# A change to a kernel

A Trainium2 kernel in raw Bass. Each change is traced through the code before it is run; then its result is given, and at the end why.

## The inputs

From the reference program:

~~~python
kernel_name = 'mk_adj_ffn_d1_adj_r2_c6b4ce'
_drawn_inputs = setup_inputs
def setup_inputs(seed: int=0):
    np.random.seed(seed)
    _w = jnp.asarray
    def _rec_inputs():
        import jax
        import jax.numpy as jnp
        _gk = jax.random.key(seed)
        x = -0.0002928 + 1 * jax.random.normal(jax.random.fold_in(_gk, 1), (32, 256, 128), jnp.float32)
        _a = jax.random.bernoulli(jax.random.fold_in(_gk, 2), 0.03125, (32, 256, 256))
        _a = jnp.logical_or(_a, jnp.swapaxes(_a, -1, -2))
        _a = jnp.logical_or(_a, jnp.eye(256, dtype=bool))
        _af = _a.astype(jnp.float32)
        adj = _af
        return (x, adj)
    x, adj = _rec_inputs()
    def _L0_gnn_setup():
        import jax, jax.numpy as jnp
        import numpy as np
        B, N, D_IN, D_OUT = (16, 512, 128, 128)
        NEG_INF = -9000000000000000.0
        LRELU_SLOPE = 0.2
        key = jax.random.key(seed)
        k1, k2, k3, k4 = jax.random.split(key, 4)
        x = jax.random.normal(k1, (B, N, D_IN), dtype=jnp.float32)
        adj_matrix = jax.random.randint(k2, (B, N, N), 0, 2).astype(jnp.float32)
        w_lim = float(np.sqrt(6.0 / (D_IN + D_OUT)))
        a_lim = float(np.sqrt(6.0 / (2 * D_OUT + 1)))
        W = jax.random.uniform(k3, (D_IN, D_OUT), minval=-w_lim, maxval=w_lim, dtype=jnp.float32)
        a = jax.random.uniform(k4, (2 * D_OUT, 1), minval=-a_lim, maxval=a_lim, dtype=jnp.float32)
        return {'x': x, 'adj_matrix': adj_matrix, 'W': W, 'a': a}
    _L0_gnn_all = _L0_gnn_setup()
    _L0_gnn_in = {k: v for k, v in _L0_gnn_all.items() if k in ('W', 'a')}
    del _L0_gnn_all
    def _L0_ffn_setup():
        import jax, jax.numpy as jnp
        import numpy as np
        TOP_K = 2
        key = jax.random.key(seed)
        ks = jax.random.split(key, 4)
        B, L, D, H, E = (8, 2048, 128, 512, 8)
        s = 0.02
        return {'x': jax.random.normal(ks[0], (B, L, D), jnp.float32), 'Wg': jax.random.normal(ks[1], (D, E), jnp.float32) * s, 'bg': jnp.zeros((E,), jnp.float32), 'W1': jax.random.normal(ks[2], (E, D, H), jnp.float32) * s, 'b1': jnp.zeros((E, H), jnp.float32), 'W2': jax.random.normal(ks[3], (E, H, D), jnp.float32) * s, 'b2': jnp.zeros((E, D), jnp.float32)}
    _L0_ffn_all = _L0_ffn_setup()
    _L0_ffn_in = {k: v for k, v in _L0_ffn_all.items() if k in ('Wg', 'bg', 'W1', 'b1', 'W2', 'b2')}
    del _L0_ffn_all
    return {'x': x, 'adj': adj, 'L0_gnn_W': _L0_gnn_in['W'], 'L0_gnn_a': _L0_gnn_in['a'], 'L0_ffn_Wg': _L0_ffn_in['Wg'], 'L0_ffn_bg': _L0_ffn_in['bg'], 'L0_ffn_W1': _L0_ffn_in['W1'], 'L0_ffn_b1': _L0_ffn_in['b1'], 'L0_ffn_W2': _L0_ffn_in['W2'], 'L0_ffn_b2': _L0_ffn_in['b2']}
def setup_inputs(seed=0):
    import zlib
    import numpy as np
    out = dict(_drawn_inputs(seed))
    spreads = {'L0_ffn_bg': (0.0, 0.1), 'L0_ffn_b1': (0.0, 0.494), 'L0_ffn_b2': (0.0, 0.1)}
    factors = {}
    for name, (base, spread) in spreads.items():
        noise = np.random.default_rng([zlib.crc32(name.encode()), seed]).standard_normal(out[name].shape)
        drawn = base * np.exp(spread * noise) if base else spread * noise
        out[name] = jnp.asarray(drawn.astype(out[name].dtype))
    for name, factor in factors.items():
        out[name] = (out[name] * factor).astype(out[name].dtype)
    return out
~~~

## The kernel

This version passes the check below. Parts that the changes do not touch are left out, as marked.

~~~python
from contextlib import ExitStack
import concourse.bass as bass
from concourse import mybir
F32 = mybir.dt.float32
F32R = mybir.dt.float32r
BF16 = mybir.dt.bfloat16
I32 = mybir.dt.int32
U32 = mybir.dt.uint32
ALU = mybir.AluOpType
ACT = mybir.ActivationFunctionType
AX = mybir.AxisListType
P = 128
G, N, D = 32, 256, 128
T = N // P
E, H, K = 8, 512, 2
C = H // P
TOK = G * N
TILES = TOK // P
ROW = D + 2
STRIDE = TOK + P
SLOTS = TOK * K // P + E
PAD_ROWS = (E) * P
XS_ROWS = E * STRIDE + PAD_ROWS
SKIP = TOK * K
NEG = -9000000000000000.0
SLOPE = 0.2
EPS = 1e-5
RB = 4
RING = 8
CH = 8
NCH = TILES // CH
SEMAPHORES = """
    consts_made ident_zero weights_in ffn_weights_in wt_ps wt_sb wa_ps wa_sb wrep_ready
    ln1_stats ln2_stats moments_ready log_ready root_ready newton1 newton2 rstd_ready
    shift_ready xhat_ready xhat_t_ps xhat_t_sb h_ps dst_ps h_sb dst_sb relu_sb
    mask_ready e_max negmax_ready p_ready rinv_ready p_t_ps p_t_sb attn_ps
    x1_ready rows_ready
    xn_t_ps xn_t_sb logits_ps logits_sb top_ready index_ready picks_ready gap_ready gap_exp
    gate_den gate_first gates_ready onehot_ready sel_ready count_ps pos_ready posmask_ready
    slots_ready base_ready dest_ready dest_moved base_init dest_init
    w1_hi w2_hi w1_lo w2_lo
    cnt_ready over_ready ntile_ready ntri_ready cumend_ready comp_ready eid_ready span_ready
    spanmul_ready rowsum_ready tab_f tab_ready pads_done dummy_done
    xt_ps xt_hi xt_lo up_ps biased gelu_done gt_ps gt_hi gt_lo down_ps y_half y_full y_scaled
    first_add second_add stored passed_pool passed_dve
""".split()
def build(nc, x, adj, W, a, Wg, bg, W1, b1, W2, b2, out):
    xs = nc.dram_tensor("routed_rows", (XS_ROWS, ROW), F32, kind="Internal").ap()
    ytok = nc.dram_tensor("expert_out", (K * TOK, D), F32, kind="Internal").ap()
    x_tiles = x.rearrange("g (t p) d -> p (g t) d", p=P)
    out_tiles = out.rearrange("g (t p) d -> p (g t) d", p=P)
    adj_tiles = adj.rearrange("g (t p) j -> g p t j", p=P)
    y_tiles = ytok.rearrange("(k n p) d -> k p n d", k=K, p=P)
    with ExitStack() as ctx:
        def sb(name, shape, dt=F32):
            return ctx.enter_context(nc.sbuf_tensor(name, shape, dt))
        s = {n: ctx.enter_context(nc.semaphore(n)) for n in SEMAPHORES}
        x_in = [ctx.enter_context(nc.semaphore(f"x_in{i}")) for i in range(2)]
        adj_in = [ctx.enter_context(nc.semaphore(f"adj_in{i}")) for i in range(2)]
        rows_sent = [ctx.enter_context(nc.semaphore(f"rows_sent{i}")) for i in range(RB)]
        tile_in = [ctx.enter_context(nc.semaphore(f"tile_in{i}")) for i in range(RING)]
        tile_out = [ctx.enter_context(nc.semaphore(f"tile_out{i}")) for i in range(RING)]
        y_in = [ctx.enter_context(nc.semaphore(f"y_in{i}")) for i in range(4)]
        bank = [ctx.enter_context(nc.psum_tensor(f"bank{i}", [P, 512], F32)) for i in range(8)]
        X = sb("X", [P, TILES, D])
        ident = sb("ident", [P, P])
        ident16 = sb("ident16", [P, P], BF16)
        tri = sb("tri", [P, P], BF16)
        ones = sb("ones", [P, P], BF16)
        iota_e = sb("iota_e", [P, E])
        Waug = sb("Waug", [P, D + 2])
        Wsb = sb("Wsb", [P, D])
        WT = sb("WT", [P, P])
        a_sb = sb("a_sb", [P, 2])
        wa2 = sb("wa2", [P, P])
        Wg_sb = sb("Wg_sb", [P, E])
        bg_rep = sb("bg_rep", [P, E])
        b1_rep = sb("b1_rep", [P, E, H])
        b2_rep = sb("b2_rep", [P, E, D])
# ... lines 80 to 82 left out
        W2hl = sb("W2hl", [P, E * C, 2, D], F32R)
        W1s = Wstage[:, 0, :]
        W2s = Wstage[:, 1, :].rearrange("p (b d) -> p b d", d=D)
        adj_sb = sb("adj_sb", [P, 2, T, N])
        stat = sb("stat", [P, 2, 2, T, 6])
# ... lines 88 to 135 left out
        def part(*shape):
            n = 1
            for d in shape:
                n *= d
            taken[0] += n
            names = "abc"[:len(shape)]
            return spare[:, taken[0] - n:taken[0]].rearrange(
                f"p ({' '.join(names)}) -> p {' '.join(names)}", **dict(zip(names, shape)))
# ... lines 144 to 156 left out
        def ready(eng, name, g):
            eng.wait_ge(s[name], g + 1)
        def freed(eng, name, g, depth=2):
            if not isinstance(g, int) or g >= depth:
                eng.wait_ge(s[name], g + 1 - depth)
        def alone(eng):
            eng.sem_inc(s["passed_pool" if eng is nc.gpsimd else "passed_dve"], 1)
        def steps_of(eng, start, count, unroll, lag, step, before=None):
            before = before or (lambda i: None)
            for i in range(start):
                if i % unroll == 0:
                    before(i)
                step(i, i % unroll)
            with eng.Fori(start, count - unroll + 1, unroll) as i0:
                before(i0)
                for j in range(unroll):
                    step(i0 + j, j)
            for i in range(count, count + lag):
                if i % unroll == 0:
                    before(i)
                step(i, i % unroll)
        def read_experts(eng, experts, first):
            def read(i):
                lo, hi = first, RING - 1
                if isinstance(i, int):
                    lo, hi = max(lo, -i), min(hi, SLOTS - i)
                _, values = nc.values_load_multi_w_load_instructions(
                    eid_i[0:1, bass.ds(i + lo, hi - lo)], engines=[eng.engine], min_val=0, max_val=E - 1,
                    skip_runtime_bounds_check_because="the table is made as a minimum with E - 1")
                for q in range(lo, hi):
                    experts[q] = values[q - lo]
            return read
        def on(i, lag, count):
            return not isinstance(i, int) or 0 <= i - lag < count
        def norms(u):
            if not isinstance(u, int):
                return slice(0, 2)
            return slice(0 if u < G else 1, 2 if u >= 4 else 1)
        LAST = 8
        AHEAD = 1
        FIRST = 12
        block = ctx.enter_context(nc.Block())
        @block.sync
        def _(sp):
            def load_x(g, b):
                freed(sp, "ln1_stats", g)
                sp.dma_start(X[:, bass.ds(g * T, T), :], x_tiles[:, bass.ds(g * T, T), :]).then_inc(x_in[b], 16)
            def load_adj(g, b):
                freed(sp, "mask_ready", g)
                sp.dma_start(adj_sb[:, b, :, :], adj_tiles[bass.ds(g, 1)].rearrange("o p t j -> (o p) t j")
                             ).then_inc(adj_in[b], 16)
            load_x(0, 0)
            sp.dma_start(Wsb[:], W).then_inc(s["weights_in"], 16)
            sp.dma_start(a_sb[:], a.rearrange("(k o) x -> o (k x)", k=2), allow_slow_non_contiguous=True).then_inc(s["weights_in"], 16)
            load_x(1, 1)
            sp.dma_start(Wg_sb[:], Wg).then_inc(s["weights_in"], 16)
            sp.dma_start(bg_rep[:], bg.rearrange("(o e) -> o e", o=1).to_broadcast([P, E])).then_inc(s["weights_in"], 16)
            load_adj(0, 0)
            load_adj(1, 1)
            for g in range(2, AHEAD + 2):
                load_x(g, g % 2)
            sp.dma_start(W1s.rearrange("p (e h) -> p e h", e=E), W1.rearrange("e d h -> d e h")).then_inc(s["ffn_weights_in"], 16)
            sp.dma_start(W2s, W2.rearrange("e (c p) d -> p (e c) d", p=P)).then_inc(s["ffn_weights_in"], 16)
            sp.dma_start(b1_rep[:].rearrange("p e h -> p (e h)"),
                         b1.rearrange("(o e) h -> o (e h)", o=1).to_broadcast([P, E * H])).then_inc(s["ffn_weights_in"], 16)
            sp.dma_start(b2_rep[:].rearrange("p e h -> p (e h)"),
                         b2.rearrange("(o e) h -> o (e h)", o=1).to_broadcast([P, E * D])).then_inc(s["ffn_weights_in"], 16)
            whole = (G - AHEAD) // 2 * 2
            with sp.Fori(2, whole - 1, 2) as g0:
                for b in range(2):
                    load_adj(g0 + b, b)
                    load_x(g0 + b + AHEAD, (b + AHEAD) % 2)
            for g in range(whole, G):
                load_adj(g, g % 2)
                if g + AHEAD < G:
                    load_x(g + AHEAD, (g + AHEAD) % 2)
            sp.wait_ge(s["consts_made"], 1)
            for t in range(E):
                sp.dma_start(xs[E * STRIDE + t * P:E * STRIDE + (t + 1) * P, :], pad_rows[:]).then_inc(s["pads_done"], 16)
            sp.wait_ge(s["tab_ready"], 1)
            for e in range(E):
                r = sp.value_load(base_i[0:1, e:e + 1], min_val=0, max_val=E * STRIDE - P)
                sp.dma_start(xs[bass.ds(r, P), :], pad_rows[:]).then_inc(s["pads_done"], 16)
            sp.wait_ge(s["pads_done"], 16 * 2 * E)
            for b in range(RB):
                sp.wait_ge(rows_sent[b], 16 * T * K * G // RB)
            def load_tile(i, b):
                r = sp.value_load(row_i[0:1, bass.ds(i, 1)], min_val=0, max_val=XS_ROWS - P)
                if not isinstance(i, int) or i >= RING:
                    sp.wait_ge(tile_out[b], (i - b) * 2)
                sp.dma_start(xt[:, b, :], xs[bass.ds(r, P), :]).then_inc(tile_in[b], 16)
            steps_of(sp, RING, SLOTS, RING, 0, load_tile)
            for b in range(RING):
                sp.wait_ge(tile_out[b], 16 * SLOTS // RING)
# ... lines 251 to 267 left out
        def _(pool):
# ... lines 269 to 274 left out
            pool.memset(low8[:], 0.0)
            pool.memset(rows[:], 0.0).then_inc(s["ident_zero"], 1)
            pool.wait_ge(s["ident_zero"], 1)
            pool.affine_select(out=ident[:], in_=ident[:], compare_op=ALU.not_equal, fill=1.0, base=0,
                               pattern=[[-1, P]], channel_multiplier=1)
# ... lines 280 to 293 left out
            pool.iota(dest[:], pattern=[[P, T], [TOK, K]], base=0, channel_multiplier=1,
                      allow_small_or_imprecise_dtypes=True).then_inc(s["consts_made"], 1)
            def send_rows(g, b):
                if not isinstance(g, int) or g >= RB:
# ... lines 298 to 304 left out
                pool.tensor_tensor(W1lo[:, bass.ds(g * P, P)], W1s[:, bass.ds(g * P, P)],
                                   W1hi[:, bass.ds(g * P, P)].bitcast(F32), ALU.subtract).then_inc(s["w1_lo"], 1)
                ready(pool, "w2_hi", g)
                alone(pool)
                pool.tensor_tensor(W2hl[:, bass.ds(g, 1), 1, :].rearrange("p o d -> p (o d)"),
                                   W2s[:, bass.ds(g, 1), :].rearrange("p o d -> p (o d)"),
                                   W2hl[:, bass.ds(g, 1), 0, :].rearrange("p o d -> p (o d)").bitcast(F32),
                                   ALU.subtract).then_inc(s["w2_lo"], 1)
                ready(pool, "dest_ready", g)
                alone(pool)
                pool.tensor_scalar(dest[:], dest[:], float(N), None, ALU.add).then_inc(s["dest_moved"], 1)
                ready(pool, "slots_ready", g)
                alone(pool)
                for t in range(T):
                    for k in range(K):
                        pool.indirect_dma_start(xs, bass.IndirectOffsetOnAxis(ap=slot[:, b, t, k:k + 1], axis=0),
                                                rows[:, b, t, k, :], None).then_inc(rows_sent[b], 16)
            pool.wait_ge(s["consts_made"], 1)
            steps_of(pool, RB, G, RB, 0, send_rows)
            def send_tile(i, b):
                ready(pool, "y_scaled", i)
                alone(pool)
                pool.indirect_dma_start(ytok, bass.IndirectOffsetOnAxis(ap=xt[:, b, D + 1:D + 2].bitcast(I32), axis=0),
                                        ys[:, b, :], None, bounds_check=SKIP - 1, oob_is_err=False
                                        ).then_inc(tile_out[b], 16)
            steps_of(pool, RING, SLOTS, RING, 0, send_tile)
        @block.tensor
        def _(pe):
            pe.wait_ge(s["consts_made"], 1)
            pe.wait_ge(s["weights_in"], 64)
            nc.tensor.transpose(bank[0][:, 0:P], Wsb[:], ident[:]).then_inc(s["wt_ps"], 1)
            pe.wait_ge(s["wt_sb"], 1)
            nc.tensor.matmul(bank[1][:, 0:2], WT[:], a_sb[:], start=True, stop=True).then_inc(s["wa_ps"], 1)
            pe.wait_ge(s["wrep_ready"], 3)
            def transpose_xhat(g, b):
                ready(pe, "xhat_ready", g)
                freed(pe, "xhat_t_sb", g, 1)
                for t in range(T):
                    m = nc.tensor.transpose(bank[0][:, t * P:(t + 1) * P], xhat[:, b, t, :], ident[:])
                m.then_inc(s["xhat_t_ps"], 1)
            def project(g, b):
                ready(pe, "xhat_t_sb", g)
                freed(pe, "h_sb", g, 1)
                for t in range(T):
                    m = nc.tensor.matmul(bank[1][:, t * (D + 2):(t + 1) * (D + 2)], xhatT[:, b, t * P:(t + 1) * P],
                                         Waug[:], start=True, stop=True)
                m.then_inc(s["h_ps"], 1)
                ready(pe, "mask_ready", g)
                freed(pe, "relu_sb", g, 1)
                for t in range(T):
                    nc.tensor.matmul(bank[2][:, t * N:(t + 1) * N], wa2[:], xhatT[:, b, :], start=True, stop=False)
                    m = nc.tensor.matmul(bank[2][:, t * N:(t + 1) * N], ident16[:], mask[:, b, t, :],
                                         start=False, stop=True)
                m.then_inc(s["dst_ps"], 1)
            def transpose_p(g, b):
                ready(pe, "p_ready", g)
                freed(pe, "p_t_sb", g, 1)
                for j in range(T):
                    for t in range(T):
                        m = nc.tensor.transpose(bank[3][:, j * N + t * P:j * N + (t + 1) * P],
                                                p_sb[:, b, t, j * P:(j + 1) * P], ident[:])
                m.then_inc(s["p_t_ps"], 1)
            def attend(g, b):
                ready(pe, "p_t_sb", g)
                freed(pe, "x1_ready", g, 1)
                for t in range(T):
                    for j in range(T):
                        m = nc.tensor.matmul(bank[4][:, t * D:(t + 1) * D], pT[:, b, j, t * P:(t + 1) * P],
                                             h_sb[:, b, j, 0:D], start=(j == 0), stop=(j == T - 1))
                m.then_inc(s["attn_ps"], 1)
            def transpose_xn(g, b, rb):
                ready(pe, "rows_ready", g)
                freed(pe, "xn_t_sb", g, 1)
                for t in range(T):
                    m = nc.tensor.transpose(bank[5][:, t * P:(t + 1) * P], rows[:, rb, t, 0, 0:D], ident[:])
                m.then_inc(s["xn_t_ps"], 1)
            def gate(g, b):
                ready(pe, "xn_t_sb", g)
                freed(pe, "logits_sb", g, 1)
                for t in range(T):
                    m = nc.tensor.matmul(bank[6][:, t * E:(t + 1) * E], xnT[:, b, t * P:(t + 1) * P], Wg_sb[:],
                                         start=True, stop=True)
                m.then_inc(s["logits_ps"], 1)
            def count(g, b):
                ready(pe, "sel_ready", g)
                freed(pe, "base_ready", g, 1)
                c = bank[7]
                nc.tensor.matmul(c[:, 0:E], tri[:], sel[:, b, 0, :], start=True, stop=True)
                nc.tensor.matmul(c[:, E:2 * E], tri[:], sel[:, b, 1, :], start=True, stop=False)
                nc.tensor.matmul(c[:, E:2 * E], ones[:], sel[:, b, 0, :], start=False, stop=True)
                nc.tensor.matmul(c[:, 2 * E:3 * E], ones[:], sel[:, b, 0, :], start=True, stop=False)
                nc.tensor.matmul(c[:, 2 * E:3 * E], ones[:], sel[:, b, 1, :], start=False, stop=True
                                 ).then_inc(s["count_ps"], 1)
            def first_layer(i, j):
                b = j % 2
                if on(i, 2, G):
                    transpose_xhat(i - 2, b)
                if on(i, 4, G):
                    transpose_p(i - 4, b)
                if on(i, 6, G):
                    transpose_xn(i - 6, b, (j - 6) % RB)
                if on(i, 4, G):
                    attend(i - 4, b)
                if on(i, 7, G):
                    count(i - 7, 1 - b)
                if on(i, 6, G):
                    gate(i - 6, b)
                if on(i, 2, G):
                    project(i - 2, b)
            steps_of(pe, FIRST, G, RB, LAST, first_layer)
            pe.wait_ge(s["tab_ready"], 1)
            pe.wait_ge(s["base_ready"], G)
            pe.wait_ge(s["w1_lo"], G)
            pe.wait_ge(s["w2_lo"], G)
            def turn_x(i, b, r):
                pe.wait_ge(tile_in[r], (i - r) * 2 + 16)
                freed(pe, "xt_lo", i)
                nc.tensor.transpose(bank[b][:, 0:P], xt[:, r, 0:D], ident[:]).then_inc(s["xt_ps"], 1)
            def up(i, b, e):
                ready(pe, "xt_lo", i)
                freed(pe, "biased", i)
                hi, lo = W1hi[:, bass.ds(e * H, H)], W1lo[:, bass.ds(e * H, H)]
                o = bank[2 + b]
                nc.tensor.matmul(o[:], xTh[:, b, :], hi, start=True, stop=False)
                nc.tensor.matmul(o[:], xTh[:, b, :], lo, start=False, stop=False)
                nc.tensor.matmul(o[:], xTl[:, b, :], hi, start=False, stop=True).then_inc(s["up_ps"], 1)
            def turn_g(i, b):
                ready(pe, "gelu_done", i)
                freed(pe, "gt_lo", i)
                for c in range(C):
                    m = nc.tensor.transpose(bank[4 + b][:, c * P:(c + 1) * P], g_sb[:, b, c * P:(c + 1) * P], ident[:])
                m.then_inc(s["gt_ps"], 1)
# ... lines 437 to 449 left out
            def expert_step(i, j):
                b = j % 2
                if on(i, 0, SLOTS):
                    turn_x(i, b, j)
                if on(i, 1, SLOTS):
                    up(i - 1, 1 - b, experts[j - 1])
                if on(i, 2, SLOTS):
                    turn_g(i - 2, b)
                if on(i, 3, SLOTS):
                    down(i - 3, 1 - b, experts[j - 3])
# ... lines 460 to 462 left out
        def _(act):
            nc.scalar.preload_act_table_set("natural_log_exp_and_others")
            act.wait_ge(s["wt_ps"], 1)
            nc.scalar.activation(WT[:], bank[0][:, 0:P], ACT.Copy).then_inc(s["wt_sb"], 1)
            def roots(u, b, step):
                n = norms(u)
                if step == 0:
                    ready(act, "moments_ready", u)
                    nc.scalar.activation(root[:, b, 0, n, :], mean_var[:, b, n, :, 1], ACT.Ln, bias=eps_t[:, 0:1]
                                         ).then_inc(s["log_ready"], 1)
                else:
                    ready(act, "log_ready", u)
                    nc.scalar.activation(root[:, b, 1, n, :], root[:, b, 0, n, :], ACT.Exp, scale=-0.5
                                         ).then_inc(s["root_ready"], 1)
            def norm1(g, b):
                ready(act, "shift_ready", g)
                freed(act, "xhat_t_ps", g)
                for t in range(T):
                    m = nc.scalar.activation(xhat[:, b, t, :], X[:, bass.ds(g * T + t, 1), :].rearrange("p o d -> p (o d)"),
                                             ACT.Identity, bias=shift[:, b, t:t + 1], scale=root[:, b, 2, 0, t:t + 1])
                m.then_inc(s["xhat_ready"], 1)
            def take_scores(g, b, step):
                if step == 1:
                    ready(act, "h_sb", g)
                    freed(act, "p_ready", g)
                    for t in range(T):
                        m = nc.scalar.activation(relu_sb[:, b, t, :], bank[2][:, t * N:(t + 1) * N], ACT.Relu,
                                                 bias=h_sb[:, b, t, D:D + 1], scale=1.0 - SLOPE)
                    m.then_inc(s["relu_sb"], 1)
                    return
                ready(act, "h_ps", g)
                freed(act, "attn_ps", g)
                nc.scalar.activation(h_sb[:, b, :, :].rearrange("p t d -> p (t d)"), bank[1][:, 0:T * (D + 2)],
                                     ACT.Copy).then_inc(s["h_sb"], 1)
                ready(act, "dst_ps", g)
                freed(act, "e_max", g)
                nc.scalar.activation(dst_sb[:, b, :, :].rearrange("p t n -> p (t n)"), bank[2][:], ACT.Copy, scale=SLOPE).then_inc(s["dst_sb"], 1)
            def exps(g, b, t):
                if t == 0:
                    ready(act, "negmax_ready", g)
                    freed(act, "p_t_ps", g)
                    freed(act, "rinv_ready", g)
                m = nc.scalar.activation(p_sb[:, b, t, :], relu_sb[:, b, t, :], ACT.Exp, bias=nmax[:, b, t:t + 1],
                                         accum_out=psums[:, b, t:t + 1])
                if t == T - 1:
                    m.then_inc(s["p_ready"], 1)
            def copy_out(g, b, ps, dst, src, done, user):
                ready(act, ps, g)
                freed(act, user, g)
                nc.scalar.activation(dst, src, ACT.Copy).then_inc(s[done], 1)
            def gate_exp(g, b):
                ready(act, "gap_ready", g)
                nc.scalar.activation(gap[:, b, 1, :], gap[:, b, 0, :], ACT.Exp).then_inc(s["gap_exp"], 1)
            def split_weights(g):
                if isinstance(g, int) and g == 0:
                    act.wait_ge(s["ffn_weights_in"], 64)
                nc.scalar.activation(W1hi[:, bass.ds(g * P, P)], W1s[:, bass.ds(g * P, P)], ACT.Copy
                                     ).then_inc(s["w1_hi"], 1)
                nc.scalar.activation(W2hl[:, bass.ds(g, 1), 0, :].rearrange("p o d -> p (o d)"),
                                     W2s[:, bass.ds(g, 1), :].rearrange("p o d -> p (o d)"), ACT.Copy
                                     ).then_inc(s["w2_hi"], 1)
            def first_layer(i, j):
                b = j % 2
                c = 1 - b
                if on(i, 3, G):
                    take_scores(i - 3, c, 0)
                if on(i, 1, G + 4):
                    roots(i - 1, c, 0)
                if on(i, 3, G):
                    take_scores(i - 3, c, 1)
                if on(i, 1, G + 4):
                    roots(i - 1, c, 1)
                if on(i, 2, G):
                    copy_out(i - 2, b, "xhat_t_ps", xhatT[:, b, :], bank[0][:, 0:N], "xhat_t_sb", "dst_ps")
                if on(i, 4, G):
                    copy_out(i - 4, b, "p_t_ps", pT[:, b, :, :].rearrange("p j n -> p (j n)"), bank[3][:],
                             "p_t_sb", "attn_ps")
                if on(i, 6, G):
                    copy_out(i - 6, b, "xn_t_ps", xnT[:, b, :], bank[5][:, 0:N], "xn_t_sb", "logits_ps")
                if on(i, 7, G):
                    gate_exp(i - 7, c)
                if on(i, 5, G):
                    split_weights(i - 5)
                if on(i, 1, G):
                    norm1(i - 1, c)
                if on(i, 3, G):
                    exps(i - 3, c, 0)
                    exps(i - 3, c, 1)
            steps_of(act, FIRST, G, 2, LAST, first_layer)
            def expert_step(i, j):
                b = j % 2
                if on(i, 0, SLOTS):
                    ready(act, "xt_ps", i)
                    freed(act, "up_ps", i)
                    nc.scalar.activation(xTh[:, b, :], bank[b][:, 0:P], ACT.Copy).then_inc(s["xt_hi"], 1)
                if on(i, 5, SLOTS):
                    n, r = i - 5, (j - 5) % RING
                    ready(act, "y_full", n)
                    if isinstance(i, int):
                        if n >= RING:
                            act.wait_ge(tile_out[r], n // RING * 16)
                    else:
                        act.wait_ge(tile_out[r], (i - j) * 2 - (0 if j >= 5 else 16))
                    nc.scalar.activation(ys[:, r, :], yb[:, 1 - b, :], ACT.Copy, scale=xt[:, r, D:D + 1]
                                         ).then_inc(s["y_scaled"], 1)
                if on(i, 2, SLOTS):
                    ready(act, "gt_ps", i - 2)
                    freed(act, "down_ps", i - 2)
                    nc.scalar.activation(gTh[:, b, :], bank[4 + b][:], ACT.Copy).then_inc(s["gt_hi"], 1)
                if on(i, 1, SLOTS):
                    ready(act, "biased", i - 1)
                    freed(act, "gt_ps", i - 1)
                    nc.scalar.activation(g_sb[:, 1 - b, :], hb[:, 1 - b, :], ACT.Gelu).then_inc(s["gelu_done"], 1)
            steps_of(act, 2 * RING, SLOTS, RING, 5, expert_step)
        @block.vector
        def _(dve):
            dve.wait_ge(s["consts_made"], 1)
            dve.tensor_copy(ident16[:], ident[:]).then_inc(s["wrep_ready"], 1)
            dve.tensor_copy(base[:], base0[:]).then_inc(s["base_init"], 1)
            dve.wait_ge(s["wa_ps"], 1)
            dve.tensor_scalar(Waug[:, D:D + 2], bank[1][:, 0:2], 1.0 - SLOPE, None, ALU.mult).then_inc(s["wrep_ready"], 1)
            dve.tensor_copy(Waug[:, 0:D], Wsb[:]).then_inc(s["wa_sb"], 1)
            dve.tensor_copy(wa2[:], bank[1][:, 1:2].to_broadcast([P, P])).then_inc(s["wrep_ready"], 1)
            dve.wait_ge(s["wa_sb"], 1)
            dve.wait_ge(s["base_init"], 1)
            def xg(g, t):
                return X[:, bass.ds(g * T + t, 1), :].rearrange("p o d -> p (o d)")
            def stats(g, b, norm, done, t):
                m = dve.bn_stats(stat[:, b, norm, t, :], xg(g, t))
                if t == T - 1:
                    m.then_inc(s[done], 1)
            def moments(i, b):
                n = norms(i)
                if n.start == 0:
                    ready(dve, "ln1_stats", i)
                if n.stop == 2:
                    ready(dve, "ln2_stats", i - 4)
                alone(dve)
                for q in range(n.start, n.stop):
                    for t in range(T):
                        m = dve.bn_aggr(mean_var[:, b, q, t, :], stat[:, b, q, t, :])
                m.then_inc(s["moments_ready"], 1)
            def newton(u, b, step):
                n = norms(u)
                src, dst, num, op, done, wait = [
                    (mean_var[:, b, n, :, 1], 2, EPS, ALU.add, "newton1", "root_ready"),
                    (root[:, b, 2, n, :], 3, -0.5, ALU.mult, "newton2", "newton1"),
                    (root[:, b, 3, n, :], 2, 1.5, ALU.add, "rstd_ready", "newton2")][step]
                ready(dve, wait, u)
                dve.scalar_tensor_tensor(out=root[:, b, dst, n, :], in0=src, scalar=num, in1=root[:, b, 1, n, :],
                                         op0=op, op1=ALU.mult).then_inc(s[done], 1)
            def make_shift(g, b):
                ready(dve, "rstd_ready", g)
                dve.scalar_tensor_tensor(out=shift[:, b, :], in0=mean_var[:, b, 0, :, 0], scalar=-1.0,
                                         in1=root[:, b, 2, 0, :], op0=ALU.mult, op1=ALU.mult
                                         ).then_inc(s["shift_ready"], 1)
            def norm2(g, rb, t, u):
# ... lines 620 to 625 left out
                if t == T - 1:
                    m.then_inc(s["rows_ready"], 1)
            def make_mask(g, b):
                dve.wait_ge(adj_in[b], (g - b) * 8 + 16)
                freed(dve, "dst_ps", g)
                dve.tensor_scalar(mask[:, b, :, :], adj_sb[:, b, :, :], 0.0, NEG / SLOPE, ALU.is_le, ALU.mult
                                  ).then_inc(s["mask_ready"], 1)
            def row_maxima(g, b):
                ready(dve, "relu_sb", g)
                ready(dve, "dst_sb", g)
                alone(dve)
                for t in range(T):
                    m = dve.tensor_tensor_reduce(relu_sb[:, b, t, :], relu_sb[:, b, t, :], dst_sb[:, b, t, :],
                                                 1.0, -3.0e38, ALU.add, ALU.max, emax[:, b, t:t + 1])
                m.then_inc(s["e_max"], 1)
            def negate_max(g, b):
                ready(dve, "e_max", g)
                dve.tensor_scalar(nmax[:, b, :], emax[:, b, :], -1.0, None, ALU.mult).then_inc(s["negmax_ready"], 1)
            def invert_sums(g, b):
                ready(dve, "p_ready", g)
                dve.reciprocal(rinv[:, b, :], psums[:, b, :]).then_inc(s["rinv_ready"], 1)
            def residual(g, b, t):
                if t == 0:
                    ready(dve, "rinv_ready", g)
                    ready(dve, "attn_ps", g)
                m = dve.scalar_tensor_tensor(out=xg(g, t), in0=bank[4][:, t * D:(t + 1) * D],
                                             scalar=rinv[:, b, t:t + 1], in1=xg(g, t), op0=ALU.mult, op1=ALU.add)
                if t == T - 1:
                    m.then_inc(s["x1_ready"], 1)
            def add_gate_bias(g, b):
                ready(dve, "logits_ps", g)
                dve.tensor_tensor(lg[:, b, :, :], bank[6][:, 0:T * E].rearrange("p (t e) -> p t e", t=T),
                                  bg_rep[:].rearrange("p (x e) -> p x e", x=1).to_broadcast([P, T, E]), ALU.add
                                  ).then_inc(s["logits_sb"], 1)
            def top_values(g, b):
                ready(dve, "logits_sb", g)
                alone(dve)
                for t in range(T):
                    m = dve.max(top[:, b, t, :], lg[:, b, t, :])
                m.then_inc(s["top_ready"], 1)
            def top_indices(g, b):
                ready(dve, "top_ready", g)
                alone(dve)
                dve.tensor_tensor(gap[:, b, 0, :], top[:, b, :, 1], top[:, b, :, 0], ALU.subtract
                                  ).then_inc(s["gap_ready"], 1)
                for t in range(T):
                    m = dve.max_index(topi[:, b, t, :], top[:, b, t, :], lg[:, b, t, :])
                m.then_inc(s["index_ready"], 1)
            def copy_picks(g, b):
                ready(dve, "index_ready", g)
                dve.tensor_copy(pick[:, b, :, :], topi[:, b, :, 0:K]).then_inc(s["picks_ready"], 1)
            def one_hot(g, b):
                ready(dve, "picks_ready", g)
                dve.tensor_tensor(hot[:, b, :, :, :].rearrange("p t k e -> p (t k) e"),
                                  iota_e[:].rearrange("p (x e) -> p x e", x=1).to_broadcast([P, T * K, E]),
                                  pick[:, b, :, :].rearrange("p t (k x) -> p (t k) x", x=1).to_broadcast([P, T * K, E]),
                                  ALU.is_equal).then_inc(s["onehot_ready"], 1)
            def select(g, b):
                ready(dve, "onehot_ready", g)
                freed(dve, "count_ps", g)
                dve.tensor_tensor(sel[:, b, :, :], hot[:, b, :, 0, :], hot[:, b, :, 1, :], ALU.add
                                  ).then_inc(s["sel_ready"], 1)
            def gates(g, b, rb, step):
                if step == 0:
                    ready(dve, "gap_exp", g)
                    dve.tensor_scalar(gap[:, b, 2, :], gap[:, b, 1, :], 1.0, None, ALU.add).then_inc(s["gate_den"], 1)
                if step == 1:
                    ready(dve, "gate_den", g)
                    dve.reciprocal(rows[:, rb, :, 0, D], gap[:, b, 2, :]).then_inc(s["gate_first"], 1)
                if step == 2:
                    ready(dve, "gate_first", g)
                    dve.tensor_tensor(rows[:, rb, :, 1, D], rows[:, rb, :, 0, D], gap[:, b, 1, :], ALU.mult
                                      ).then_inc(s["gates_ready"], 1)
# ... lines 699 to 719 left out
            def first_layer(i, j):
# ... lines 721 to 745 left out
                if route_on:
                    one_hot(i - 7, c)
                if roots_on:
                    newton(i - 1, c, 2)
                if route_on:
                    select(i - 7, c)
                if place_on:
                    place(i - 8, b, r8, 2)
                if norm_on:
                    make_shift(i - 1, c)
                if score_on:
                    row_maxima(i - 3, c)
                if route_on:
                    gates(i - 7, c, r7, 0)
                if score_on:
                    negate_max(i - 3, c)
                if sum_on:
                    invert_sums(i - 4, b)
                if route_on:
                    gates(i - 7, c, r7, 1)
                if sum_on:
                    residual(i - 4, b, 0)
                if route_on:
                    gates(i - 7, c, r7, 2)
                if sum_on:
                    residual(i - 4, b, 1)
                if on(i, 0, G):
                    dve.wait_ge(x_in[b], (i - b) * 8 + 16)
                    alone(dve)
                    stats(i, b, 0, "ln1_stats", 0)
                    stats(i, b, 0, "ln1_stats", 1)
                if sum_on:
                    ready(dve, "x1_ready", i - 4)
                    alone(dve)
                    stats(i - 4, b, 1, "ln2_stats", 0)
                    stats(i - 4, b, 1, "ln2_stats", 1)
                if norm_on:
                    make_mask(i - 1, c)
                if on(i, 0, G + 4):
                    moments(i, b)
            steps_of(dve, FIRST, G, RB, LAST, first_layer)
            dve.wait_ge(s["base_ready"], G)
            dve.tensor_tensor(cnt[:], base[0:1, :], base0[0:1, :], ALU.subtract).then_inc(s["cnt_ready"], 1)
            dve.tensor_copy(base_i[:], base[0:1, :]).then_inc(s["tab_f"], 1)
            dve.wait_ge(s["cnt_ready"], 1)
            dve.tensor_tensor(over[:], cnt[:].rearrange("o (e x) -> o e x", x=1).to_broadcast([1, E, TILES]),
                              edge[:].rearrange("o (x n) -> o x n", x=1).to_broadcast([1, E, TILES]),
                              ALU.is_gt).then_inc(s["over_ready"], 1)
            dve.wait_ge(s["over_ready"], 1)
            dve.tensor_reduce(ntile[:], over[:], AX.X, ALU.add).then_inc(s["ntile_ready"], 1)
            dve.wait_ge(s["ntile_ready"], 1)
            dve.tensor_tensor(ntri[:], low8[:], ntile[:].rearrange("o (x e) -> o x e", x=1).to_broadcast([1, E, E]),
                              ALU.mult).then_inc(s["ntri_ready"], 1)
            dve.tensor_scalar(span[:], ntile[:], -float(P), float(STRIDE), ALU.mult, ALU.add
# ... lines 800 to 802 left out
            dve.wait_ge(s["cumend_ready"], 1)
            dve.tensor_tensor(comp[:], tile_no[:].rearrange("o (n x) -> o n x", x=1).to_broadcast([1, SLOTS, E]),
                              cumend[:].rearrange("o (x e) -> o x e", x=1).to_broadcast([1, SLOTS, E]),
                              ALU.is_ge).then_inc(s["comp_ready"], 1)
            dve.wait_ge(s["comp_ready"], 1)
            dve.wait_ge(s["span_ready"], 1)
            dve.tensor_reduce(eid[:], comp[:], AX.X, ALU.add).then_inc(s["eid_ready"], 1)
            dve.tensor_tensor(compm[:], comp[:], span[:].rearrange("o (x e) -> o x e", x=1).to_broadcast([1, SLOTS, E]),
                              ALU.mult).then_inc(s["spanmul_ready"], 1)
            dve.wait_ge(s["spanmul_ready"], 1)
            dve.tensor_reduce(rowsum[:], compm[:], AX.X, ALU.add).then_inc(s["rowsum_ready"], 1)
            dve.wait_ge(s["eid_ready"], 1)
            dve.tensor_scalar(eid_i[:, 0:SLOTS], eid[:], float(E - 1), None, ALU.min).then_inc(s["tab_f"], 1)
            dve.wait_ge(s["rowsum_ready"], 1)
            dve.tensor_tensor(row_i[:, 0:SLOTS], rowsum[:], row0[:], ALU.add).then_inc(s["tab_f"], 1)
            dve.wait_ge(s["tab_f"], 3)
            dve.nop().then_inc(s["tab_ready"], 1)
            def expert_step(i, j):
                b = j % 2
                if on(i, 3, SLOTS):
                    ready(dve, "gt_hi", i - 3)
                    dve.tensor_tensor(gTl[:, 1 - b, :], bank[5 - b][:], gTh[:, 1 - b, :].bitcast(F32), ALU.subtract
                                      ).then_inc(s["gt_lo"], 1)
                if on(i, 0, SLOTS):
                    ready(dve, "xt_hi", i)
                    dve.tensor_tensor(xTl[:, b, :], bank[b][:, 0:P], xTh[:, b, :].bitcast(F32), ALU.subtract
                                      ).then_inc(s["xt_lo"], 1)
                if on(i, 1, SLOTS):
                    n, q, e = i - 1, 1 - b, experts[j - 1]
                    ready(dve, "up_ps", n)
                    freed(dve, "gelu_done", n)
                    dve.tensor_tensor(hb[:, q, :], bank[2 + q][:],
                                      b1_rep[:, bass.ds(e, 1), :].rearrange("p o h -> p (o h)"), ALU.add
                                      ).then_inc(s["biased"], 1)
                if on(i, 4, SLOTS):
                    n, e = i - 4, experts[j - 4]
                    ready(dve, "down_ps", n)
                    dve.tensor_tensor(ya[:, b, :], bank[6 + b][:, 0:D],
                                      b2_rep[:, bass.ds(e, 1), :].rearrange("p o h -> p (o h)"), ALU.add
                                      ).then_inc(s["y_half"], 1)
                    ready(dve, "y_half", n)
                    freed(dve, "y_scaled", n)
                    dve.tensor_tensor(yb[:, b, :], bank[6 + b][:, D:2 * D], ya[:, b, :], ALU.add
                                      ).then_inc(s["y_full"], 1)
# ... lines 847 to 855 left out
_INS = ['x', 'adj', 'L0_gnn_W', 'L0_gnn_a', 'L0_ffn_Wg', 'L0_ffn_bg', 'L0_ffn_W1', 'L0_ffn_b1', 'L0_ffn_W2', 'L0_ffn_b2']
def kernel(**inputs):
# ... lines 858 to 863 left out
    for name in _INS:
        v = _np.ascontiguousarray(inputs[name])
        arrays[f"in_{name}_dram"] = v
        args.append(nc.dram_tensor(f"in_{name}_dram", v.shape, _mybir.dt.from_np(v.dtype), kind="ExternalInput").ap())
    args.append(nc.dram_tensor("out_dram", (G, N, D), _mybir.dt.float32, kind="ExternalOutput").ap())
# ... lines 869 to 872 left out
~~~

## The check

Each version is built for the chip and then run in the instruction-level simulator with its race detector on. The run must end, and the outputs must be finite and agree with the reference within bounds. A version can fail by a data race, a semaphore race, a deadlock, NaN or inf, wrong values, a read of memory that it has not written, or a refusal by the build. The simulator fills memory that was never written with NaN and refuses most reads of bytes that still belong to an earlier tile. The race detector takes semaphore waits and drains, with what follows from them, as order. Queue order serves between TensorE's matmuls and transposes, except in the row-tile case below; on another engine it does not order a compute instruction's write after an earlier compute instruction's read, whatever the distance. It also counts as data races, when nothing orders them, two engines on one PSUM bank and 32-partition quadrant, reads included; two matmuls from different row tiles of one tiling mode into one bank and quadrant; and two Pool instructions in which different Q7 cores both read or both write the same 16 partitions, the cores being counted from each operand's start partition. A wait on an engine's compute instruction covers its earlier compute instructions. Most reads of SBUF or PSUM bytes last written under another tensor's name are refused, padding included.

## Change 1, to the kernel above

~~~diff
--- before.py
+++ after.py
@@ -30,7 +30,7 @@
 CH = 8
 NCH = TILES // CH
 SEMAPHORES = """
-    consts_made ident_zero weights_in ffn_weights_in wt_ps wt_sb wa_ps wa_sb wrep_ready
+    consts_made ident_zero small_in biases_in wt_ps wt_sb wa_ps wa_sb wrep_ready
     ln1_stats ln2_stats moments_ready log_ready root_ready newton1 newton2 rstd_ready
     shift_ready xhat_ready xhat_t_ps xhat_t_sb h_ps dst_ps h_sb dst_sb relu_sb
     mask_ready e_max negmax_ready p_ready rinv_ready p_t_ps p_t_sb attn_ps
@@ -50,6 +50,7 @@
     x_tiles = x.rearrange("g (t p) d -> p (g t) d", p=P)
     out_tiles = out.rearrange("g (t p) d -> p (g t) d", p=P)
     adj_tiles = adj.rearrange("g (t p) j -> g p t j", p=P)
+    W2_chunks = W2.rearrange("e (c p) d -> p (e c) d", p=P)
     y_tiles = ytok.rearrange("(k n p) d -> k p n d", k=K, p=P)
     with ExitStack() as ctx:
         def sb(name, shape, dt=F32):
@@ -57,6 +58,7 @@
         s = {n: ctx.enter_context(nc.semaphore(n)) for n in SEMAPHORES}
         x_in = [ctx.enter_context(nc.semaphore(f"x_in{i}")) for i in range(2)]
         adj_in = [ctx.enter_context(nc.semaphore(f"adj_in{i}")) for i in range(2)]
+        weights_in = [ctx.enter_context(nc.semaphore(f"weights_in{i}")) for i in range(C)]
         rows_sent = [ctx.enter_context(nc.semaphore(f"rows_sent{i}")) for i in range(RB)]
         tile_in = [ctx.enter_context(nc.semaphore(f"tile_in{i}")) for i in range(RING)]
         tile_out = [ctx.enter_context(nc.semaphore(f"tile_out{i}")) for i in range(RING)]
@@ -193,7 +195,6 @@
                 return slice(0, 2)
             return slice(0 if u < G else 1, 2 if u >= 4 else 1)
         LAST = 8
-        AHEAD = 1
         FIRST = 12
         block = ctx.enter_context(nc.Block())
         @block.sync
@@ -205,31 +206,35 @@
                 freed(sp, "mask_ready", g)
                 sp.dma_start(adj_sb[:, b, :, :], adj_tiles[bass.ds(g, 1)].rearrange("o p t j -> (o p) t j")
                              ).then_inc(adj_in[b], 16)
+            def load_weights(g, e, c):
+                freed(sp, "w2_hi", g, C)
+                sp.dma_start(W1s[:, bass.ds(g * P, P)],
+                             W1[bass.ds(e, 1), :, c * P:(c + 1) * P].rearrange("o d h -> (o d) h")
+                             ).then_inc(weights_in[c], 16)
+                sp.dma_start(W2s[:, bass.ds(g, 1), :], W2_chunks[:, bass.ds(g, 1), :]).then_inc(weights_in[c], 16)
             load_x(0, 0)
-            sp.dma_start(Wsb[:], W).then_inc(s["weights_in"], 16)
-            sp.dma_start(a_sb[:], a.rearrange("(k o) x -> o (k x)", k=2), allow_slow_non_contiguous=True).then_inc(s["weights_in"], 16)
+            sp.dma_start(Wsb[:], W).then_inc(s["small_in"], 16)
+            sp.dma_start(a_sb[:], a.rearrange("(k o) x -> o (k x)", k=2), allow_slow_non_contiguous=True).then_inc(s["small_in"], 16)
             load_x(1, 1)
-            sp.dma_start(Wg_sb[:], Wg).then_inc(s["weights_in"], 16)
-            sp.dma_start(bg_rep[:], bg.rearrange("(o e) -> o e", o=1).to_broadcast([P, E])).then_inc(s["weights_in"], 16)
-            load_adj(0, 0)
-            load_adj(1, 1)
-            for g in range(2, AHEAD + 2):
-                load_x(g, g % 2)
-            sp.dma_start(W1s.rearrange("p (e h) -> p e h", e=E), W1.rearrange("e d h -> d e h")).then_inc(s["ffn_weights_in"], 16)
-            sp.dma_start(W2s, W2.rearrange("e (c p) d -> p (e c) d", p=P)).then_inc(s["ffn_weights_in"], 16)
+            sp.dma_start(Wg_sb[:], Wg).then_inc(s["small_in"], 16)
+            sp.dma_start(bg_rep[:], bg.rearrange("(o e) -> o e", o=1).to_broadcast([P, E])).then_inc(s["small_in"], 16)
+            def load_graph(g, e, c):
+                load_adj(g, c % 2)
+                if not isinstance(g, int) or g >= 1 and g + 1 < G:
+                    load_x(g + 1, (c + 1) % 2)
+                load_weights(g, e, c)
+            for g in range(C):
+                load_graph(g, 0, g)
+            assert G == E * C
+            with sp.Fori(1, E - 1) as e:
+                for c in range(C):
+                    load_graph(e * C + c, e, c)
+            for g in range(G - C, G):
+                load_graph(g, E - 1, g % C)
             sp.dma_start(b1_rep[:].rearrange("p e h -> p (e h)"),
-                         b1.rearrange("(o e) h -> o (e h)", o=1).to_broadcast([P, E * H])).then_inc(s["ffn_weights_in"], 16)
+                         b1.rearrange("(o e) h -> o (e h)", o=1).to_broadcast([P, E * H])).then_inc(s["biases_in"], 16)
             sp.dma_start(b2_rep[:].rearrange("p e h -> p (e h)"),
-                         b2.rearrange("(o e) h -> o (e h)", o=1).to_broadcast([P, E * D])).then_inc(s["ffn_weights_in"], 16)
-            whole = (G - AHEAD) // 2 * 2
-            with sp.Fori(2, whole - 1, 2) as g0:
-                for b in range(2):
-                    load_adj(g0 + b, b)
-                    load_x(g0 + b + AHEAD, (b + AHEAD) % 2)
-            for g in range(whole, G):
-                load_adj(g, g % 2)
-                if g + AHEAD < G:
-                    load_x(g + AHEAD, (g + AHEAD) % 2)
+                         b2.rearrange("(o e) h -> o (e h)", o=1).to_broadcast([P, E * D])).then_inc(s["biases_in"], 16)
             sp.wait_ge(s["consts_made"], 1)
             for t in range(E):
                 sp.dma_start(xs[E * STRIDE + t * P:E * STRIDE + (t + 1) * P, :], pad_rows[:]).then_inc(s["pads_done"], 16)
@@ -331,7 +336,7 @@
         @block.tensor
         def _(pe):
             pe.wait_ge(s["consts_made"], 1)
-            pe.wait_ge(s["weights_in"], 64)
+            pe.wait_ge(s["small_in"], 64)
             nc.tensor.transpose(bank[0][:, 0:P], Wsb[:], ident[:]).then_inc(s["wt_ps"], 1)
             pe.wait_ge(s["wt_sb"], 1)
             nc.tensor.matmul(bank[1][:, 0:2], WT[:], a_sb[:], start=True, stop=True).then_inc(s["wa_ps"], 1)
@@ -405,12 +410,12 @@
                     transpose_xn(i - 6, b, (j - 6) % RB)
                 if on(i, 4, G):
                     attend(i - 4, b)
-                if on(i, 7, G):
-                    count(i - 7, 1 - b)
                 if on(i, 6, G):
                     gate(i - 6, b)
                 if on(i, 2, G):
                     project(i - 2, b)
+                if on(i, 7, G):
+                    count(i - 7, 1 - b)
             steps_of(pe, FIRST, G, RB, LAST, first_layer)
             pe.wait_ge(s["tab_ready"], 1)
             pe.wait_ge(s["base_ready"], G)
@@ -513,9 +518,8 @@
             def gate_exp(g, b):
                 ready(act, "gap_ready", g)
                 nc.scalar.activation(gap[:, b, 1, :], gap[:, b, 0, :], ACT.Exp).then_inc(s["gap_exp"], 1)
-            def split_weights(g):
-                if isinstance(g, int) and g == 0:
-                    act.wait_ge(s["ffn_weights_in"], 64)
+            def split_weights(g, c):
+                act.wait_ge(weights_in[c], (g - c) * 8 + 32)
                 nc.scalar.activation(W1hi[:, bass.ds(g * P, P)], W1s[:, bass.ds(g * P, P)], ACT.Copy
                                      ).then_inc(s["w1_hi"], 1)
                 nc.scalar.activation(W2hl[:, bass.ds(g, 1), 0, :].rearrange("p o d -> p (o d)"),
@@ -528,10 +532,10 @@
                     take_scores(i - 3, c, 0)
                 if on(i, 1, G + 4):
                     roots(i - 1, c, 0)
+                if on(i, 1, G + 4):
+                    roots(i - 1, c, 1)
                 if on(i, 3, G):
                     take_scores(i - 3, c, 1)
-                if on(i, 1, G + 4):
-                    roots(i - 1, c, 1)
                 if on(i, 2, G):
                     copy_out(i - 2, b, "xhat_t_ps", xhatT[:, b, :], bank[0][:, 0:N], "xhat_t_sb", "dst_ps")
                 if on(i, 4, G):
@@ -541,14 +545,14 @@
                     copy_out(i - 6, b, "xn_t_ps", xnT[:, b, :], bank[5][:, 0:N], "xn_t_sb", "logits_ps")
                 if on(i, 7, G):
                     gate_exp(i - 7, c)
-                if on(i, 5, G):
-                    split_weights(i - 5)
+                if on(i, 3, G):
+                    split_weights(i - 3, (j - 3) % C)
                 if on(i, 1, G):
                     norm1(i - 1, c)
                 if on(i, 3, G):
                     exps(i - 3, c, 0)
                     exps(i - 3, c, 1)
-            steps_of(act, FIRST, G, 2, LAST, first_layer)
+            steps_of(act, FIRST, G, C, LAST, first_layer)
             def expert_step(i, j):
                 b = j % 2
                 if on(i, 0, SLOTS):
@@ -755,10 +759,16 @@
                     make_shift(i - 1, c)
                 if score_on:
                     row_maxima(i - 3, c)
+                if on(i, 0, G):
+                    dve.wait_ge(x_in[b], (i - b) * 8 + 16)
+                    alone(dve)
+                    stats(i, b, 0, "ln1_stats", 0)
+                if score_on:
+                    negate_max(i - 3, c)
+                if on(i, 0, G):
+                    stats(i, b, 0, "ln1_stats", 1)
                 if route_on:
                     gates(i - 7, c, r7, 0)
-                if score_on:
-                    negate_max(i - 3, c)
                 if sum_on:
                     invert_sums(i - 4, b)
                 if route_on:
@@ -769,18 +779,13 @@
                     gates(i - 7, c, r7, 2)
                 if sum_on:
                     residual(i - 4, b, 1)
-                if on(i, 0, G):
-                    dve.wait_ge(x_in[b], (i - b) * 8 + 16)
-                    alone(dve)
-                    stats(i, b, 0, "ln1_stats", 0)
-                    stats(i, b, 0, "ln1_stats", 1)
+                if norm_on:
+                    make_mask(i - 1, c)
                 if sum_on:
                     ready(dve, "x1_ready", i - 4)
                     alone(dve)
                     stats(i - 4, b, 1, "ln2_stats", 0)
                     stats(i - 4, b, 1, "ln2_stats", 1)
-                if norm_on:
-                    make_mask(i - 1, c)
                 if on(i, 0, G + 4):
                     moments(i, b)
             steps_of(dve, FIRST, G, RB, LAST, first_layer)
@@ -817,6 +822,7 @@
             dve.tensor_tensor(row_i[:, 0:SLOTS], rowsum[:], row0[:], ALU.add).then_inc(s["tab_f"], 1)
             dve.wait_ge(s["tab_f"], 3)
             dve.nop().then_inc(s["tab_ready"], 1)
+            dve.wait_ge(s["biases_in"], 32)
             def expert_step(i, j):
                 b = j % 2
                 if on(i, 3, SLOTS):
~~~

### Trace

1. The hunks, in the diff's order.
- Semaphore names: `small_in` and `biases_in` replace the two old names.
- `W2_chunks` is a DRAM view of `W2`. The list `weights_in[0..3]` adds four semaphores.
- `AHEAD` goes.
- SP: `load_weights` moves one [128,128] piece of `W1` and one of `W2` per graph into `W1s` and `W2s`. `load_graph` interleaves it with `load_adj` and `load_x`. The bias loads move last.
- PE: the second wait is renamed, and `count` (bank 7) moves after `gate` (bank 6) and `project` (banks 1, 2).
- ACT: `split_weights(i - 3, (j - 3) % C)` replaces `i - 5`. `roots` step 1 goes before `take_scores` step 1. The unroll goes from 2 to 4.
- DVE: ln1 `stats` moves up around `negate_max`, `gates` step 0 moves down, `make_mask` goes ahead of the ln2 stats, and a wait on `biases_in` is added.

2. Names and space. The printed list holds 95 names and the old lists held 28, so the sum goes from 123 to 127 semaphores, against the 256 on the core in the Trainium skill's architecture overview, of which some are reserved. No SBUF tensor is added. The `weights_in{i}` names collide with nothing.

3. SP loop coverage. Plain trips run g = 0..3. `Fori(1, E - 1)` gives e = 1..6 with an exclusive end, the reading that `count - unroll + 1` in `steps_of` is written for, so g = 4..27. The tail covers 28..31. `load_x(g + 1)` runs for g = 1..30, giving x 2..31, and x 0 and 1 come first. Each x loads once. Buffer numbers: g=1 gives x 2 on `(1+1)%2 = 0`, g=7 (c=3) gives x 8 on 0, and g=30 (c=2) gives x 31 on 1. These match parity. Adjacency uses `c % 2`, and C is even, so it equals g % 2.

4. Addresses. `W1[bass.ds(e, 1), :, c*P:(c+1)*P]` fills `W1s` columns from g*128 = e*512 + c*128. `up` reads `bass.ds(e * H, H)`, the same layout. For `W2_chunks`, (e c) has steps 65536 and 16384 elements with C = 4, so it merges into one dimension. Index g=5 is expert 1, chunk 1, and `W2s[:, 5]` is the slot that chunk has in the full copy. Shapes are [128,128] to [128,128] and [128,1,128] to [128,1,128], all F32 on SP, so no cast. The innermost runs are 512 B.

5. Does `weights_in[c]` mix two graphs? Each graph adds 16 + 16. ACT waits `(g - c) * 8 + 32`: g=0 gives 32, g=4 gives 64, g=31 (c=3) gives 256. That is all that was issued on the semaphore by then. The Trainium skill's DMA page warns that two DMAs in flight can fill each other's counts. Here the wait asks for the whole sum of both. Graph g+4 is issued only after `freed(sp, "w2_hi", g, C)`, for g=4 a wait for 1. ACT's `w2_hi` for graph 0 follows its own wait for 32. The next increments are therefore ordered after the previous wait.

6. Does ACT's index c match g? In the loop i0 is a multiple of 4. With j=0, g = i0-3 and c = (-3)%4 = 1; g=9 at i=12 gives 9%4 = 1. With j=3, c = 0 and g = 12 at i = 15. The loop runs 12..28, and the tail i = 32..34 covers g = 29..31. `FIRST` = 12 and G = 32 are both multiples of 4, so no trip is lost. Parity b is unchanged.

7. Pool reads of the staged weights. The printed part of `send_rows` subtracts from `W1s`; the wait ahead of it is left out and unchanged. The W2 subtraction follows `ready(pool, "w2_hi", g)`, whose producer on ACT comes after both DMAs have landed. An earlier split only brings that data forward. The weight loads write each column of `W1s` and `W2s` once, so none of them overwrites a pending read.

8. Can the new SP waits close a cycle? Take DVE trip i, needing x i. SP issues it inside graph i-1, after `load_adj(i-1)`, which needs mask i-3 (DVE trip i-2), and after `load_weights(i-2)`, which needs the split of i-6 (ACT trip i-3). Its own `ln1_stats` need is stats i-2. ACT trip i-3 needs DVE work of trips up to i-3 and PE work of trips up to i-3. For i=12: mask 9 at trip 10, split 6 at trip 9. ACT trip i waits for weights i-3, which need the split i-7 from ACT trip i-4. Every edge points backwards. At the start, weights 0..3 need no split, and `load_adj(2)` needs mask 0, made at DVE trip 1 from x 0 and adj 0.

9. PE order. At trip i, `gate(i-6)` needs `xn_t_sb` of i-6 (ACT trip i) and `logits_sb` of i-7. The latter needs `gate(i-7)` of PE trip i-1. `project(i-2)` needs mask i-2 (DVE trip i-1), `xhat_t_sb` i-2, and relu i-3 from ACT trip i. ACT's relu needs `dst_ps` i-3 from PE trip i-1. None needs `count(i-7)`. DVE's `place(i-8)` uses a count from PE trip i-1, whose preceding `project(i-3)` needs ACT trip i-1 only. Could a consumer have relied on a gate wait to cover count? `select` waits on `count_ps` explicitly. The waits in `place` are left out, so that reader cannot be read off the page. Bank 7 rewriting stays behind `freed(pe, "base_ready", g, 1)`.

10. ACT order. `roots` step 1 waits only for its own `log_ready`. Its write to `root[:, b, 1]` must follow DVE's `newton(u-2)`. Step 0 already waited for moments u, which DVE issues after that newton. For u=34 the old reader is newton 32 at DVE trip 33, and moments 34 is at trip 34: covered. `take_scores` step 1 reads bank 2 after the `dst_ps` wait in step 0, and PE rewrites that bank only after `relu_sb`.

11. DVE ln1 stats, moved up. The write to `stat[:, b, 0]` must follow `bn_aggr` of trip i-2, and queue order does not count there. Newton step 2 of i-1 is ahead of it in trip i. Its chain runs through `root_ready` and `log_ready` from `moments_ready` of i-1, which covers i-2. The move does not pass above that chain. `ln1_stats` is incremented at t = 1, after `negate_max`, which waits only for this trip's own `e_max`.

12. `negate_max` writes `nmax[b]`, last read by exps of i-5. DVE waited for `p_ready` i-5 in `invert_sums` at trip i-1, so placing it earlier in trip i is safe. `gates` step 0 still precedes step 1. The moved `make_mask(i-1)` waits for adj, (g-b)*8+16, and for `dst_ps` of i-3, which PE made in trip i-1. The ln2 stats still wait for `x1_ready`, and `moments` waits for both stats.

13. Biases. ACT's old wait for 64 covered four loads, two of them biases. Now `dve.wait_ge(s["biases_in"], 32)` stands before the expert steps that read `b1_rep` and `b2_rep`. SP issues them after graph 31, which needs only the split of 27, so that wait ends. The small loads still total 64 at PE, and DVE reads `Wsb` and `bg_rep` after `wa_ps`.

14. Weighing. No printed line gives a stale read, a short count or a cycle. The riskiest new access is ACT's read of `W1s` and `W2s` while later pieces stream in. It is closed by `act.wait_ge(weights_in[c], (g - c) * 8 + 32)` with `freed(sp, "w2_hi", g, C)`. What remains is the unseen waits of `place` and how the builder takes the loop without a step and the added loop expressions. The forecast is a pass.

Verdict before the run: it passes the check (chance of passing: 84 in 100).

### Result

The version passed the check.

## Why change 1 passed

A near version deadlocked:

~~~text
DeadlockException: Deadlock detected!
simulate(): machine quiescent with 9 timeline(s) still parked — deadlock:
  Core 0: SP waits for ACT, ACT waits for DVE, DVE waits for SP.
  The program has branches, so an instruction said to be still to come may never run.
  Core 0: SP is stuck at I-71 (DMACopy, kernel.py:211): w2_hi (Sem160) is 0 and must be >= 1. ACT I-2966 (Activation, kernel.py:525) would add 1, but comes 15 instructions after I-2943, where ACT is stuck; 13 more instructions would add to it.
[cut]
~~~

From that version to this one (the hunks that bear on the fault; 3 others are left out):

~~~diff
--- before.py
+++ after.py
@@ -208,9 +208,9 @@
                              ).then_inc(adj_in[b], 16)
             def load_weights(g, e, c):
-                freed(sp, "w2_hi", g)
+                freed(sp, "w2_hi", g, C)
                 sp.dma_start(W1s[:, bass.ds(g * P, P)],
                              W1[bass.ds(e, 1), :, c * P:(c + 1) * P].rearrange("o d h -> (o d) h")
-                             ).then_inc(weights_in[c % 2], 16)
-                sp.dma_start(W2s[:, bass.ds(g, 1), :], W2_chunks[:, bass.ds(g, 1), :]).then_inc(weights_in[c % 2], 16)
+                             ).then_inc(weights_in[c], 16)
+                sp.dma_start(W2s[:, bass.ds(g, 1), :], W2_chunks[:, bass.ds(g, 1), :]).then_inc(weights_in[c], 16)
             load_x(0, 0)
             sp.dma_start(Wsb[:], W).then_inc(s["small_in"], 16)
@@ -546,6 +546,6 @@
                 if on(i, 7, G):
                     gate_exp(i - 7, c)
-                if on(i, 5, G):
-                    split_weights(i - 5, c)
+                if on(i, 3, G):
+                    split_weights(i - 3, (j - 3) % C)
                 if on(i, 1, G):
                     norm1(i - 1, c)
~~~

The easiest place to break is the new wait in SP's load queue: `freed(sp, "w2_hi", g, C)` stands ahead of later `load_x` calls. In the passing version, graph g waits for the split of g-4, which `split_weights(i - 3, (j - 3) % C)` puts in ACT trip g-1. By then SP has issued x through g+1 and adj through g, so ACT trip g-1 can finish.

The near version used depth 2 and `split_weights(i - 5, c)`. Its message has SP at `w2_hi` 0, needing 1, which is `load_weights` for g=2. x 3 has been issued; x 4 belongs to graph 3. The split of 0 stands in ACT trip 5, behind `roots(i - 1, c, 0)`, which needs moments 4 and so x 4. DVE lacks x 4. That is the reported ring SP, ACT, DVE; ACT's exact wait is not printed; if DVE's order is that of the passing version, it is likely `negmax_ready` in ACT trip 4, since `negate_max` of graph 1 stands behind the wait for x 4 in DVE trip 4.

By count, either the depth or the earlier split alone would open the ring (not run). Depth `C` also needs `C` semaphores with `(g - c) * 8 + 32`, so that each graph's pair cannot fill another's count. The deciding rule comes from the code: a wait in SP's stream holds back every load after it.

On a chip. No chip run of this version is shown, and a pass in the simulator leaves that open.

The trace in hindsight. The forecast was right, decided by step 8's backward edges, with step 5 for the counts.

False details:
- Step 8, "made at DVE trip 1 from x 0 and adj 0": mask 0 reads only adj 0, and trip 1 first waits for x 1.
- Step 9, "needs ACT trip i-1 only": `project(i-3)` also waits for mask i-3, from DVE trip i-2.
- Step 13, "needs only the split of 27": graph 31's `load_adj` also needs mask 29.

None changes the result. Recounted and true: 123 to 127 semaphores, 256 at g=31, and the splits of graphs 9 to 31 in ACT trips 12 to 34.

Steps 7 and 9 leaned on left-out lines of `send_rows` and `place`. For the checker, the pass settles those waits and the loop without a step.

To carry over. When chunked loads gated by a consumer's progress join a queue that also feeds that consumer's upstream work, compute for the first gated chunk which trip frees it and whether every input of that trip was issued before the gate. When the gate's depth grows, check that there are enough semaphores for the loads in flight.
